# A change to a kernel

A Trainium2 kernel in Tile for eight cores. Each change is traced through the code before it is run; then its result is given, and at the end why.

## The inputs

From the reference program:

~~~python
kernel_name = 'mk_adj_resnorm_d4_adj_r2_cc016d'
~~~

The reference program's inputs, by name, type and shape, before any split over the cores:

~~~text
x: bfloat16 [64, 128, 256]
adj: bfloat16 [128, 128]
L0_gnn_w_qkv: bfloat16 [256, 768]
L0_gnn_w_proj: bfloat16 [256, 256]
L0_gnn_b_proj: bfloat16 [256]
L0_gnn_ln_gamma: bfloat16 [256]
L0_gnn_ln_beta: bfloat16 [256]
L1_gnn_w3_w: bfloat16 [256, 512]
L1_gnn_w3_b: bfloat16 [256]
L1_gnn_u3_w: bfloat16 [256, 256]
L1_gnn_u3_b: bfloat16 [256]
L1_gnn_w4_w: bfloat16 [256, 512]
L1_gnn_w4_b: bfloat16 [256]
L1_gnn_w5_w: bfloat16 [256, 512]
L1_gnn_w5_b: bfloat16 [256]
L1_gnn_u5_w: bfloat16 [256, 256]
L1_gnn_u5_b: bfloat16 [256]
L2_gnn_W: bfloat16 [256, 256]
L2_gnn_a: bfloat16 [512, 1]
L2_gnn_beta: bfloat16 [1]
L3_gnn_Wq: bfloat16 [256, 256]
L3_gnn_Wk: bfloat16 [256, 256]
L3_gnn_Wv: bfloat16 [256, 256]
~~~

## The kernel

This version passes the check below.

~~~python
from concourse import mybir
from concourse.masks import make_identity
BF = mybir.dt.bfloat16
F32 = mybir.dt.float32
AF = mybir.ActivationFunctionType
ALU = mybir.AluOpType
AX = mybir.AxisListType
NB_CORE = 8
G = 4
EPS = 1e-5
def input_shard_spec():
    return {"x": (("core_a", "core_b", "hbm"), None, None)}
def kernel(tc, ins, outs):
    nc = tc.nc
    V, S, P, T = nc.vector, nc.scalar, nc.gpsimd, nc.tensor
    out = outs[0]
    NG = NB_CORE // G
    NBC = G * 128
    with (
        tc.sbuf_pool(name="const", bufs=1) as cp,
        tc.sbuf_pool(name="work", bufs=2) as wp,
        tc.psum_pool(name="ps", bufs=8) as pp,
    ):
        def ps(shape, dt=F32):
            return pp.tile(shape, dt, name="ps", tag="ps")
        adj = cp.tile([128, 128], BF, name="adj")
        nc.scalar.dma_start(adj[:], ins["adj"][:, :])
        xs = []
        for g in range(NG):
            xg = cp.tile([128, G, 256], BF, name=f"x{g}")
            nc.sync.dma_start(xg[:], ins["x"][g * G:(g + 1) * G, :, :].rearrange("b n d -> n b d"))
            xs.append(xg)
        wqkv = cp.tile([128, 2, 768], BF, name="wqkv")
        nc.scalar.dma_start(wqkv[:], ins["L0_gnn_w_qkv"][:, :].rearrange("(k p) o -> p k o", p=128))
        def ldw(nm, eng, cols=256):
            t = cp.tile([128, 2, cols], BF, name="w_" + nm)
            eng.dma_start(t[:], ins[nm][:, :].rearrange("(k p) o -> p k o", p=128))
            return t
        wpr = ldw("L0_gnn_w_proj", nc.scalar)
        w3 = ldw("L1_gnn_w3_w", nc.sync, 512)
        w4 = ldw("L1_gnn_w4_w", nc.sync, 512)
        w5 = ldw("L1_gnn_w5_w", nc.sync, 512)
        u3 = ldw("L1_gnn_u3_w", nc.scalar)
        u5 = ldw("L1_gnn_u5_w", nc.scalar)
        w2 = ldw("L2_gnn_W", nc.sync)
        wq = ldw("L3_gnn_Wq", nc.scalar)
        wk = ldw("L3_gnn_Wk", nc.scalar)
        wv = ldw("L3_gnn_Wv", nc.scalar)
        def bcast(nm, n):
            t = cp.tile([128, n], BF, name="bc_" + nm)
            src = ins[nm]
            src = src[:, :].rearrange("a b -> (a b)") if len(src.shape) == 2 else src[:]
            nc.gpsimd.dma_start(t[:], src.partition_broadcast(128))
            return t
        gam = bcast("L0_gnn_ln_gamma", 256)
        bet = bcast("L0_gnn_ln_beta", 256)
        bpj = bcast("L0_gnn_b_proj", 256)
        a12 = bcast("L2_gnn_a", 512)
        bet2 = bcast("L2_gnn_beta", 1)
        def bias2(nm):
            t = cp.tile([128, 2], BF, name="b_" + nm)
            nc.gpsimd.dma_start(t[:], ins[nm][:].rearrange("(k p) -> p k", p=128))
            return t
        b3, bu3, b4, b5, bu5 = (bias2("L1_gnn_" + n) for n in ("w3_b", "u3_b", "w4_b", "w5_b", "u5_b"))
        ident = cp.tile([128, 128], BF, name="ident")
        make_identity(nc, ident[:])
        ones_n = cp.tile([128, 128], BF, name="ones_n")
        V.memset(ones_n[:], 1.0 / 128.0)
        ones_c = cp.tile([128, 256], BF, name="ones_c")
        V.memset(ones_c[:], 1.0)
        mhalf = cp.tile([128, 8], F32, name="mhalf")
        V.memset(mhalf[:], -0.5)
        mone = cp.tile([128, 1], F32, name="mone")
        V.memset(mone[:], -1.0)
        def transpose_to(dst, src_blocks, eng):
            n = len(src_blocks)
            t = ps([128, n, 128], BF)
            for i, s in enumerate(src_blocks):
                T.transpose(t[:, i, :], s, ident[:])
            if eng is S:
                S.copy(dst, t[:])
            else:
                eng.tensor_copy(dst, t[:])
        adjT = cp.tile([128, 128], BF, name="adjT")
        transpose_to(adjT[:].rearrange("p (a b) -> p a b", a=1), [adj[:]], V)
        maskT = cp.tile([128, 128], BF, name="maskT")
        V.tensor_scalar(maskT[:], adjT[:], 0.0, None, op0=ALU.not_equal)
        def prep():
            st = cp.tile([128, 2], F32, name="wpsum")
            V.reduce_sum(st[:], wpr[:], axis=AX.X)
            V.tensor_scalar(st[:], st[:], 1.0 / 256.0, None, op0=ALU.mult)
            wpc = cp.tile([128, 2, 256], BF, name="wpc")
            for k in range(2):
                V.tensor_scalar(wpc[:, k, :], wpr[:, k, :], st[:, k:k + 1], None, op0=ALU.subtract)
            bs = cp.tile([128, 1], F32, name="bpsum")
            V.reduce_sum(bs[:], bpj[:], axis=AX.X)
            V.tensor_scalar(bs[:], bs[:], 1.0 / 256.0, None, op0=ALU.mult)
            bpc = cp.tile([128, 256], BF, name="bpc")
            V.tensor_scalar(bpc[:], bpj[:], bs[:], None, op0=ALU.subtract)
            return wpc, bpc
        wpc, bpc = prep()
        def summed(w, nm):
            t = cp.tile([128, 2, 256], BF, name=nm)
            V.tensor_tensor(t[:], w[:, :, 0:256], w[:, :, 256:512], op=ALU.add)
            return t
        def wT(w, nm, eng, scale=None):
            t = cp.tile([128, 2, 256], BF, name=nm)
            p = ps([128, 2, 256], BF)
            for k in range(2):
                for o in range(2):
                    T.transpose(p[:, k, o * 128:(o + 1) * 128], w[:, o, k * 128:(k + 1) * 128], ident[:])
            if scale is None:
                if eng is S:
                    S.copy(t[:], p[:])
                else:
                    V.tensor_copy(t[:], p[:])
            else:
                V.tensor_scalar(t[:], p[:], scale, None, op0=ALU.mult)
            return t
        def prep_l1():
            s3, s4, s5 = summed(w3, "s3"), summed(w4, "s4"), summed(w5, "s5")
            d34 = cp.tile([128, 2, 256], BF, name="d34")
            V.tensor_tensor(d34[:], s3[:], s4[:], op=ALU.subtract)
            r = [wT(s4, "W4T", V), wT(d34, "D34T", S), wT(s5, "W5T", V), wT(u3, "U3T", S), wT(u5, "U5T", V, 0.5)]
            br = cp.tile([128, 2], F32, name="br")
            V.tensor_tensor(br[:], b4[:], bu3[:], op=ALU.add)
            V.tensor_scalar(br[:], br[:], 0.5, None, op0=ALU.mult)
            bz = cp.tile([128, 2], F32, name="bz")
            V.tensor_tensor(bz[:], b3[:], bu3[:], op=ALU.add)
            V.tensor_scalar(bz[:], bz[:], 0.5, None, op0=ALU.mult)
            bh = cp.tile([128, 2], F32, name="bh")
            V.tensor_tensor(bh[:], b5[:], bu5[:], op=ALU.add)
            return r + [br, bz, bh]
        def prep_l2():
            reps = []
            for j in range(2):
                wa = cp.tile([128, 2], F32, name=f"wa{j}")
                scr = cp.tile([128, 2, 256], F32, name="wascr")
                V.tensor_tensor(scr[:], w2[:], a12[:, j * 256:(j + 1) * 256].unsqueeze(1).to_broadcast([128, 2, 256]), op=ALU.mult)
                V.reduce_sum(wa[:], scr[:], axis=AX.X)
                rep = cp.tile([128, 2, 128], BF, name=f"warep{j}")
                for k in range(2):
                    V.tensor_scalar(rep[:, k, :], ones_c[:, 0:128], wa[:, k:k + 1], None, op0=ALU.mult)
                reps.append(rep)
            bI = cp.tile([128, 128], BF, name="bI")
            V.tensor_scalar(bI[:], ident[:], bet2[:], None, op0=ALU.mult)
            return reps + [bI]
        def prep_l3():
            M = cp.tile([128, 2, 256], BF, name="M")
            p = ps([128, 2, 256])
            for d in range(2):
                for k in range(2):
                    T.matmul(p[:, d, :], lhsT=wq[:, k, d * 128:(d + 1) * 128], rhs=wk[:, k, :], start=(k == 0), stop=(k == 1))
            S.copy(M[:], p[:])
            wvt = wT(wv, "WvT", V)
            st = cp.tile([128, 2], F32, name="wvsum")
            V.reduce_sum(st[:], wvt[:], axis=AX.X)
            V.tensor_scalar(st[:], st[:], 1.0 / 256.0, None, op0=ALU.mult)
            wvc = cp.tile([128, 2, 256], BF, name="wvc")
            for k in range(2):
                V.tensor_scalar(wvc[:, k, :], wvt[:, k, :], st[:, k:k + 1], None, op0=ALU.subtract)
            return M, wvc
        def rsqrt(dst, src, tmp, scale, eps):
            P.tensor_scalar(tmp, src, scale, eps, op0=ALU.mult, op1=ALU.add)
            P.tensor_tensor(dst, tmp, mhalf[:, 0:tmp.shape[1]], op=ALU.pow)
        def layernorm(y, dst, nm):
            st = wp.tile([128, G, 6], F32, name="lnst")
            mv = wp.tile([128, G, 2], F32, name="lnmv")
            rs = wp.tile([128, G], F32, name="lnrs")
            tmp = wp.tile([128, G], F32, name="lntmp")
            for b in range(G):
                V.bn_stats(st[:, b, :], y[:, b, :])
                V.bn_aggr(mv[:, b, :], st[:, b, :])
            rsqrt(rs[:], mv[:, :, 1], tmp[:], 1.0, EPS)
            for b in range(G):
                V.tensor_scalar(dst[:, b, :], y[:, b, :], mv[:, b, 0:1], rs[:, b:b + 1], op0=ALU.subtract, op1=ALU.mult)
        def xT_of(x, nm, eng=V):
            t = wp.tile([128, 2, G, 128], BF, name=nm, tag="xT", bufs=3)
            for b0 in range(0, G, 4):
                gb = min(4, G - b0)
                p = ps([128, 2, gb, 128], BF)
                for d in range(2):
                    for b in range(gb):
                        T.transpose(p[:, d, b, :], x[:, b0 + b, d * 128:(d + 1) * 128], ident[:])
                eng.tensor_copy(t[:, :, b0:b0 + gb, :], p[:])
            return t
        def l0(g):
            x = xs[g]
            xT = xT_of(x, "xT")
            qk = wp.tile([128, 4, G, 128], BF, name="qk")
            for m in range(4):
                p = ps([128, NBC])
                for k in range(2):
                    T.matmul(p[:], lhsT=wqkv[:, k, m * 128:(m + 1) * 128], rhs=xT[:, k, :, :], start=(k == 0), stop=(k == 1))
                if m % 2 == 0:
                    S.copy(qk[:, m, :, :], p[:])
                else:
                    V.tensor_copy(qk[:, m, :, :], p[:])
            yield
            v = wp.tile([128, G, 8, 33], BF, name="v")
            P.memset(v[:, :, :, 32:33], 1.0)
            for b in range(0, G, 2):
                p = ps([128, 2, 8, 32])
                for bb in range(2):
                    for k in range(2):
                        T.matmul(p[:, bb, :, :], lhsT=xT[:, k, b + bb, :], rhs=wqkv[:, k, 512:768], start=(k == 0), stop=(k == 1))
                S.copy(v[:, b:b + 2, :, 0:32], p[:])
            yield
            o_n = wp.tile([128, G, 8, 32], BF, name="o_n")
            rc = wp.tile([128, G, 8], F32, name="rc")
            for b in range(0, G, 2):
                banks = [ps([128, 2, 2, 128]) for _ in range(4)]
                for bb in range(2):
                    for t in range(2):
                        for r in range(4):
                            T.matmul(banks[r][:, bb, t, :], lhsT=qk[32 * r:32 * r + 32, 2 + t, b + bb, :],
                                     rhs=qk[32 * r:32 * r + 32, t, b + bb, :], start=True, stop=True)
                prob = wp.tile([128, 4, 2, 2, 128], BF, name="prob")
                for r in range(4):
                    S.activation(prob[:, r], banks[r][:], AF.Exp, scale=32.0 ** -0.5)
                    V.tensor_tensor(prob[:, r], prob[:, r], maskT[:].unsqueeze(1).unsqueeze(1).to_broadcast([128, 2, 2, 128]), op=ALU.mult)
                for bb in range(2):
                    po = ps([128, 8, 33])
                    for t in range(2):
                        for r in range(4):
                            h = 4 * t + r
                            T.matmul(po[:, h, :], lhsT=prob[:, r, bb, t, :], rhs=v[:, b + bb, h, :], start=True, stop=True)
                    V.reciprocal(rc[:, b + bb, :], po[:, :, 32])
                    V.tensor_tensor(o_n[:, b + bb], po[:, :, 0:32], rc[:, b + bb, :].unsqueeze(2).to_broadcast([128, 8, 32]), op=ALU.mult)
                yield
            oT = xT_of(o_n[:].rearrange("p b h d -> p b (h d)"), "oT")
            xb = wp.tile([128, G, 256], BF, name="xb")
            P.tensor_tensor(xb[:], x[:], bet[:].unsqueeze(1).to_broadcast([128, G, 256]), op=ALU.add)
            y = wp.tile([128, G, 256], BF, name="y0", tag="y")
            ssq = wp.tile([128, G], F32, name="ssq")
            rs0 = wp.tile([128, G], F32, name="rs0")
            tmp0 = wp.tile([128, G], F32, name="tmp0")
            g1 = wp.tile([128, G, 256], BF, name="g1")
            sqs = wp.tile([128, 256], BF, name="sqs")
            pj = []
            for b in range(0, G, 2):
                p = ps([128, 2, 256])
                pj.append(p)
                for bb in range(2):
                    for k in range(2):
                        T.matmul(p[:, bb, :], lhsT=oT[:, k, b + bb, :], rhs=wpc[:, k, :], start=(k == 0), stop=False)
                    T.matmul(p[:, bb, :], lhsT=ones_n[:], rhs=bpc[:], start=False, stop=True)
                    S.activation(sqs[:], p[:, bb, :], AF.Square, accum_out=ssq[:, b + bb:b + bb + 1])
                rsqrt(rs0[:, b:b + 2], ssq[:, b:b + 2], tmp0[:, b:b + 2], 1.0 / 256.0, EPS)
                for bb in range(2):
                    V.tensor_scalar(g1[:, b + bb, :], gam[:], rs0[:, b + bb:b + bb + 1], 1.0, op0=ALU.mult, op1=ALU.add)
                V.tensor_tensor(y[:, b:b + 2, :], p[:], g1[:, b:b + 2, :], op=ALU.mult)
                V.tensor_tensor(y[:, b:b + 2, :], y[:, b:b + 2, :], xb[:, b:b + 2, :], op=ALU.add)
            yield
            x1 = wp.tile([128, G, 256], BF, name="x1")
            layernorm(y, x1, "x1")
            yield x1
        def l1(g, x1, W):
            W4T, D34T, W5T, U3T, U5T, br, bz, bh = W
            hT = xT_of(x1, "hT0")
            hn = x1
            yield
            for step in range(3):
                aT = wp.tile([128, 2, G, 128], BF, name="aT")
                for d in range(2):
                    p = ps([128, G, 128])
                    for b in range(G):
                        T.matmul(p[:, b, :], lhsT=hn[:, b, d * 128:(d + 1) * 128], rhs=adjT[:], start=True, stop=True)
                    if d == 0:
                        S.copy(aT[:, d], p[:])
                    else:
                        V.tensor_copy(aT[:, d], p[:])
                yield
                rh = wp.tile([128, 2, G, 128], BF, name="rh")
                tz = wp.tile([128, 2, G, 128], BF, name="tz")
                hv = wp.tile([128, 2, G, 128], BF, name="hv")
                for o in range(2):
                    osl = slice(o * 128, (o + 1) * 128)
                    p = ps([128, G, 128])
                    for k in range(2):
                        T.matmul(p[:], lhsT=U3T[:, k, osl], rhs=hT[:, k], start=(k == 0), stop=False, skip_group_check=True)
                    for k in range(2):
                        T.matmul(p[:], lhsT=W4T[:, k, osl], rhs=aT[:, k], start=False, stop=(k == 1), skip_group_check=True)
                    S.activation(rh[:, o], p[:], AF.Tanh, bias=br[:, o:o + 1], scale=0.5)
                    for k in range(2):
                        T.matmul(p[:], lhsT=D34T[:, k, osl], rhs=aT[:, k], start=False, stop=(k == 1), skip_group_check=True)
                    S.activation(tz[:, o], p[:], AF.Tanh, bias=bz[:, o:o + 1], scale=0.5)
                    V.tensor_scalar(rh[:, o], rh[:, o], 1.0, None, op0=ALU.add)
                    V.tensor_tensor(rh[:, o], rh[:, o], hT[:, o], op=ALU.mult)
                    V.tensor_scalar(tz[:, o], tz[:, o], 0.5, 0.5, op0=ALU.mult, op1=ALU.add)
                yield
                hT2 = wp.tile([128, 2, G, 128], BF, name="hT")
                for o in range(2):
                    osl = slice(o * 128, (o + 1) * 128)
                    p = ps([128, G, 128])
                    for k in range(2):
                        T.matmul(p[:], lhsT=W5T[:, k, osl], rhs=aT[:, k], start=(k == 0), stop=False)
                    for k in range(2):
                        T.matmul(p[:], lhsT=U5T[:, k, osl], rhs=rh[:, k], start=False, stop=(k == 1))
                    S.activation(hv[:, o], p[:], AF.Tanh, bias=bh[:, o:o + 1])
                    V.tensor_tensor(hv[:, o], hv[:, o], hT[:, o], op=ALU.subtract)
                    V.tensor_tensor(hv[:, o], hv[:, o], tz[:, o], op=ALU.mult)
                    V.tensor_tensor(hT2[:, o], hv[:, o], hT[:, o], op=ALU.add)
                hT = hT2
                yield
                if step < 2:
                    hn = wp.tile([128, G, 256], BF, name="hn")
                else:
                    y = wp.tile([128, G, 256], BF, name="y1", tag="y")
                for b0 in range(0, G, 4):
                    gb = min(4, G - b0)
                    p = ps([128, gb, 256], BF)
                    for b in range(gb):
                        for d in range(2):
                            T.transpose(p[:, b, d * 128:(d + 1) * 128], hT[:, d, b0 + b, :], ident[:])
                    if step < 2:
                        V.tensor_copy(hn[:, b0:b0 + gb, :], p[:])
                    else:
                        V.tensor_tensor(y[:, b0:b0 + gb, :], p[:], x1[:, b0:b0 + gb, :], op=ALU.add)
                yield
            x2 = wp.tile([128, G, 256], BF, name="x2")
            layernorm(y, x2, "x2")
            yield x2
        def l2(g, x2, W):
            wr1, wr2, bI = W
            xT = xT_of(x2, "x2T")
            pe = ps([128, G, 128])
            for k in range(2):
                T.matmul(pe[:], lhsT=wr2[:, k, :], rhs=xT[:, k], start=(k == 0), stop=False, skip_group_check=True)
            for b in range(G):
                for k in range(2):
                    T.matmul(pe[:, b, :], lhsT=xT[:, k, b, :], rhs=wr1[:, k, :], start=False, stop=(k == 1), skip_group_check=True)
            em = wp.tile([128, G, 128], F32, name="em")
            V.tensor_tensor(em[:], pe[:], adj[:].unsqueeze(1).to_broadcast([128, G, 128]), op=ALU.mult)
            V.scalar_tensor_tensor(em[:], em[:], 0.2, em[:], op0=ALU.mult, op1=ALU.max)
            yield
            h = wp.tile([128, G, 256], BF, name="h2")
            for b in range(0, G, 2):
                p = ps([128, 2, 256])
                for bb in range(2):
                    for k in range(2):
                        T.matmul(p[:, bb, :], lhsT=xT[:, k, b + bb, :], rhs=w2[:, k, :], start=(k == 0), stop=(k == 1))
                S.copy(h[:, b:b + 2, :], p[:])
            nm = wp.tile([128, G], F32, name="nm")
            V.tensor_reduce(nm[:], em[:], axis=AX.X, op=ALU.max, negate=True)
            sm = wp.tile([128, G], F32, name="sm")
            at = wp.tile([128, G, 128], BF, name="at")
            for b in range(G):
                S.activation(at[:, b, :], em[:, b, :], AF.Exp, bias=nm[:, b:b + 1], accum_out=sm[:, b:b + 1])
            V.reciprocal(sm[:], sm[:])
            for b in range(G):
                V.scalar_tensor_tensor(at[:, b, :], at[:, b, :], sm[:, b:b + 1], bI[:], op0=ALU.mult, op1=ALU.add)
            yield
            aT = wp.tile([128, G, 128], BF, name="attT")
            transpose_to(aT[:], [at[:, b, :] for b in range(G)], V)
            y = wp.tile([128, G, 256], BF, name="y2", tag="y")
            E = wp.tile([128, G, 256], BF, name="E2")
            for b in range(0, G, 2):
                p = ps([128, 2, 256])
                for bb in range(2):
                    T.matmul(p[:, bb, :], lhsT=aT[:, b + bb, :], rhs=h[:, b + bb, :], start=True, stop=False)
                    T.matmul(p[:, bb, :], lhsT=ones_n[:], rhs=ones_c[:], start=False, stop=True)
                S.activation(E[:, b:b + 2, :], p[:], AF.Exp, bias=mone[:])
                V.scalar_tensor_tensor(y[:, b:b + 2, :], E[:, b:b + 2, :], 1.0, p[:], op0=ALU.min, op1=ALU.max)
                V.tensor_tensor(y[:, b:b + 2, :], y[:, b:b + 2, :], x2[:, b:b + 2, :], op=ALU.add)
            yield
            x3 = wp.tile([128, G, 256], BF, name="x3")
            layernorm(y, x3, "x3")
            yield x3
        def l3(g, x3, W):
            M, wvc = W
            xT = xT_of(x3, "x3T")
            tT = wp.tile([128, 2, G, 128], BF, name="tT")
            for m in range(2):
                p = ps([128, NBC])
                for k in range(2):
                    T.matmul(p[:], lhsT=M[:, k, m * 128:(m + 1) * 128], rhs=xT[:, k], start=(k == 0), stop=(k == 1))
                if m == 0:
                    S.copy(tT[:, m], p[:])
                else:
                    V.tensor_copy(tT[:, m], p[:])
            v3 = wp.tile([128, G, 256], BF, name="v3")
            for b in range(0, G, 2):
                p = ps([128, 2, 256])
                for bb in range(2):
                    for k in range(2):
                        T.matmul(p[:, bb, :], lhsT=xT[:, k, b + bb, :], rhs=wvc[:, k, :], start=(k == 0), stop=(k == 1))
                S.copy(v3[:, b:b + 2, :], p[:])
            yield
            rm = wp.tile([128, G, 128], BF, name="rm")
            p = ps([128, G, 128])
            for b in range(G):
                for k in range(2):
                    T.matmul(p[:, b, :], lhsT=xT[:, k, b, :], rhs=tT[:, k, b, :], start=(k == 0), stop=(k == 1))
            V.tensor_tensor(rm[:], p[:], adj[:].unsqueeze(1).to_broadcast([128, G, 128]), op=ALU.mult)
            sq = wp.tile([128, G, 128], BF, name="sq")
            S.activation(sq[:], rm[:], AF.Square)
            pn = ps([128, G])
            for b in range(G):
                T.matmul(pn[:, b:b + 1], lhsT=sq[:, b, :], rhs=ones_c[:, 0:1], start=True, stop=True)
            n2 = wp.tile([128, G], F32, name="n2")
            rn = wp.tile([128, G], F32, name="rn")
            V.tensor_copy(n2[:], pn[:])
            P.tensor_tensor(rn[:], n2[:], mhalf[:, 0:G], op=ALU.pow)
            yield
            y = wp.tile([128, G, 256], BF, name="y3", tag="y")
            for b in range(0, G, 2):
                p = ps([128, 2, 256])
                for bb in range(2):
                    T.matmul(p[:, bb, :], lhsT=rm[:, b + bb, :], rhs=v3[:, b + bb, :], start=True, stop=True)
                    V.scalar_tensor_tensor(y[:, b + bb, :], p[:, bb, :], rn[:, b + bb:b + bb + 1], x3[:, b + bb, :], op0=ALU.mult, op1=ALU.add)
            yield
            x4 = wp.tile([128, G, 256], BF, name="x4")
            layernorm(y, x4, "x4")
            every = wp.tile([128, 8, G, 256], BF, name="every")
            with tc.collective(replica_groups=[list(range(8))], shared_outs=[every[:]], sems=1) as cc:
                (recv,) = cc.sems
                inc = cc.remote_dma_broadcast_einops(every[:].rearrange("p r b d -> p r (b d)"), x4[:].rearrange("p b d -> p (b d)"), remote_sem=recv, repeat="R p f -> S p R f")
                cc.wait_inc(recv, inc, acquire=[every[:]])
            for b in range(G):
                src = out[:, :, :].rearrange("(r b) n d -> b n r d", b=NB_CORE)
                nc.sync.dma_start(src[g * G + b], every[:, :, b, :])
            yield
        def chain(g):
            x1 = yield from gen_last(l0(g))
            x2 = yield from gen_last(l1(g, x1, WL1()))
            x3 = yield from gen_last(l2(g, x2, WL2()))
            yield from gen_last(l3(g, x3, WL3()))
        def gen_last(gen):
            last = None
            for item in gen:
                if item is not None:
                    last = item
                yield
            return last
        cache = {}
        def once(key, fn):
            def get():
                if key not in cache:
                    cache[key] = fn()
                return cache[key]
            return get
        WL1, WL2, WL3 = once(1, prep_l1), once(2, prep_l2), once(3, prep_l3)
        for g in range(NG):
            for _ in chain(g):
                pass
~~~

## The check

Each version is built for the chip and then run in the instruction-level simulator with its race detector on. The run must end, and the outputs must be finite and agree with the reference within bounds. A version can fail by a data race, a semaphore race, a deadlock, NaN or inf, wrong values, a read of memory that it has not written, or a refusal by the build. The simulator fills memory that was never written with NaN and refuses most reads of bytes that still belong to an earlier tile. Tile gives a tile its slot at its first write; tiles of one tag take their slots in the order in which the code first writes them, while other ready work may be reordered; a deadlock over slots is found when the kernel is built.

## Change 1, to the kernel above

~~~diff
--- before.py
+++ after.py
@@ -21,8 +21,11 @@
         tc.sbuf_pool(name="work", bufs=2) as wp,
         tc.psum_pool(name="ps", bufs=8) as pp,
     ):
+        cur = [0]
         def ps(shape, dt=F32):
-            return pp.tile(shape, dt, name="ps", tag="ps")
+            return pp.tile(shape, dt, name="ps", tag=f"ps{cur[0]}", bufs=8 // NG)
+        def wt(shape, dt, name, tag=None, bufs=1):
+            return wp.tile(shape, dt, name=name, tag=f"{tag or name}_{cur[0]}", bufs=bufs)
         adj = cp.tile([128, 128], BF, name="adj")
         nc.scalar.dma_start(adj[:], ins["adj"][:, :])
         xs = []
@@ -164,10 +167,10 @@
             P.tensor_scalar(tmp, src, scale, eps, op0=ALU.mult, op1=ALU.add)
             P.tensor_tensor(dst, tmp, mhalf[:, 0:tmp.shape[1]], op=ALU.pow)
         def layernorm(y, dst, nm):
-            st = wp.tile([128, G, 6], F32, name="lnst")
-            mv = wp.tile([128, G, 2], F32, name="lnmv")
-            rs = wp.tile([128, G], F32, name="lnrs")
-            tmp = wp.tile([128, G], F32, name="lntmp")
+            st = wt([128, G, 6], F32, name="lnst")
+            mv = wt([128, G, 2], F32, name="lnmv")
+            rs = wt([128, G], F32, name="lnrs")
+            tmp = wt([128, G], F32, name="lntmp")
             for b in range(G):
                 V.bn_stats(st[:, b, :], y[:, b, :])
                 V.bn_aggr(mv[:, b, :], st[:, b, :])
@@ -175,7 +178,7 @@
             for b in range(G):
                 V.tensor_scalar(dst[:, b, :], y[:, b, :], mv[:, b, 0:1], rs[:, b:b + 1], op0=ALU.subtract, op1=ALU.mult)
         def xT_of(x, nm, eng=V):
-            t = wp.tile([128, 2, G, 128], BF, name=nm, tag="xT", bufs=3)
+            t = wt([128, 2, G, 128], BF, name=nm, tag="xT", bufs=2)
             for b0 in range(0, G, 4):
                 gb = min(4, G - b0)
                 p = ps([128, 2, gb, 128], BF)
@@ -187,7 +190,7 @@
         def l0(g):
             x = xs[g]
             xT = xT_of(x, "xT")
-            qk = wp.tile([128, 4, G, 128], BF, name="qk")
+            qk = wt([128, 4, G, 128], BF, name="qk")
             for m in range(4):
                 p = ps([128, NBC])
                 for k in range(2):
@@ -197,7 +200,7 @@
                 else:
                     V.tensor_copy(qk[:, m, :, :], p[:])
             yield
-            v = wp.tile([128, G, 8, 33], BF, name="v")
+            v = wt([128, G, 8, 33], BF, name="v")
             P.memset(v[:, :, :, 32:33], 1.0)
             for b in range(0, G, 2):
                 p = ps([128, 2, 8, 32])
@@ -206,8 +209,8 @@
                         T.matmul(p[:, bb, :, :], lhsT=xT[:, k, b + bb, :], rhs=wqkv[:, k, 512:768], start=(k == 0), stop=(k == 1))
                 S.copy(v[:, b:b + 2, :, 0:32], p[:])
             yield
-            o_n = wp.tile([128, G, 8, 32], BF, name="o_n")
-            rc = wp.tile([128, G, 8], F32, name="rc")
+            o_n = wt([128, G, 8, 32], BF, name="o_n")
+            rc = wt([128, G, 8], F32, name="rc")
             for b in range(0, G, 2):
                 banks = [ps([128, 2, 2, 128]) for _ in range(4)]
                 for bb in range(2):
@@ -215,7 +218,7 @@
                         for r in range(4):
                             T.matmul(banks[r][:, bb, t, :], lhsT=qk[32 * r:32 * r + 32, 2 + t, b + bb, :],
                                      rhs=qk[32 * r:32 * r + 32, t, b + bb, :], start=True, stop=True)
-                prob = wp.tile([128, 4, 2, 2, 128], BF, name="prob")
+                prob = wt([128, 4, 2, 2, 128], BF, name="prob")
                 for r in range(4):
                     S.activation(prob[:, r], banks[r][:], AF.Exp, scale=32.0 ** -0.5)
                     V.tensor_tensor(prob[:, r], prob[:, r], maskT[:].unsqueeze(1).unsqueeze(1).to_broadcast([128, 2, 2, 128]), op=ALU.mult)
@@ -229,14 +232,14 @@
                     V.tensor_tensor(o_n[:, b + bb], po[:, :, 0:32], rc[:, b + bb, :].unsqueeze(2).to_broadcast([128, 8, 32]), op=ALU.mult)
                 yield
             oT = xT_of(o_n[:].rearrange("p b h d -> p b (h d)"), "oT")
-            xb = wp.tile([128, G, 256], BF, name="xb")
+            xb = wt([128, G, 256], BF, name="xb")
             P.tensor_tensor(xb[:], x[:], bet[:].unsqueeze(1).to_broadcast([128, G, 256]), op=ALU.add)
-            y = wp.tile([128, G, 256], BF, name="y0", tag="y")
-            ssq = wp.tile([128, G], F32, name="ssq")
-            rs0 = wp.tile([128, G], F32, name="rs0")
-            tmp0 = wp.tile([128, G], F32, name="tmp0")
-            g1 = wp.tile([128, G, 256], BF, name="g1")
-            sqs = wp.tile([128, 256], BF, name="sqs")
+            y = wt([128, G, 256], BF, name="y0", tag="y")
+            ssq = wt([128, G], F32, name="ssq")
+            rs0 = wt([128, G], F32, name="rs0")
+            tmp0 = wt([128, G], F32, name="tmp0")
+            g1 = wt([128, G, 256], BF, name="g1")
+            sqs = wt([128, 256], BF, name="sqs")
             pj = []
             for b in range(0, G, 2):
                 p = ps([128, 2, 256])
@@ -252,7 +255,7 @@
                 V.tensor_tensor(y[:, b:b + 2, :], p[:], g1[:, b:b + 2, :], op=ALU.mult)
                 V.tensor_tensor(y[:, b:b + 2, :], y[:, b:b + 2, :], xb[:, b:b + 2, :], op=ALU.add)
             yield
-            x1 = wp.tile([128, G, 256], BF, name="x1")
+            x1 = wt([128, G, 256], BF, name="x1")
             layernorm(y, x1, "x1")
             yield x1
         def l1(g, x1, W):
@@ -261,7 +264,7 @@
             hn = x1
             yield
             for step in range(3):
-                aT = wp.tile([128, 2, G, 128], BF, name="aT")
+                aT = wt([128, 2, G, 128], BF, name="aT")
                 for d in range(2):
                     p = ps([128, G, 128])
                     for b in range(G):
@@ -271,9 +274,9 @@
                     else:
                         V.tensor_copy(aT[:, d], p[:])
                 yield
-                rh = wp.tile([128, 2, G, 128], BF, name="rh")
-                tz = wp.tile([128, 2, G, 128], BF, name="tz")
-                hv = wp.tile([128, 2, G, 128], BF, name="hv")
+                rh = wt([128, 2, G, 128], BF, name="rh")
+                tz = wt([128, 2, G, 128], BF, name="tz")
+                hv = wt([128, 2, G, 128], BF, name="hv")
                 for o in range(2):
                     osl = slice(o * 128, (o + 1) * 128)
                     p = ps([128, G, 128])
@@ -289,7 +292,7 @@
                     V.tensor_tensor(rh[:, o], rh[:, o], hT[:, o], op=ALU.mult)
                     V.tensor_scalar(tz[:, o], tz[:, o], 0.5, 0.5, op0=ALU.mult, op1=ALU.add)
                 yield
-                hT2 = wp.tile([128, 2, G, 128], BF, name="hT")
+                hT2 = wt([128, 2, G, 128], BF, name="hT", bufs=2)
                 for o in range(2):
                     osl = slice(o * 128, (o + 1) * 128)
                     p = ps([128, G, 128])
@@ -304,9 +307,9 @@
                 hT = hT2
                 yield
                 if step < 2:
-                    hn = wp.tile([128, G, 256], BF, name="hn")
+                    hn = wt([128, G, 256], BF, name="hn")
                 else:
-                    y = wp.tile([128, G, 256], BF, name="y1", tag="y")
+                    y = wt([128, G, 256], BF, name="y1", tag="y")
                 for b0 in range(0, G, 4):
                     gb = min(4, G - b0)
                     p = ps([128, gb, 256], BF)
@@ -318,7 +321,7 @@
                     else:
                         V.tensor_tensor(y[:, b0:b0 + gb, :], p[:], x1[:, b0:b0 + gb, :], op=ALU.add)
                 yield
-            x2 = wp.tile([128, G, 256], BF, name="x2")
+            x2 = wt([128, G, 256], BF, name="x2")
             layernorm(y, x2, "x2")
             yield x2
         def l2(g, x2, W):
@@ -330,31 +333,31 @@
             for b in range(G):
                 for k in range(2):
                     T.matmul(pe[:, b, :], lhsT=xT[:, k, b, :], rhs=wr1[:, k, :], start=False, stop=(k == 1), skip_group_check=True)
-            em = wp.tile([128, G, 128], F32, name="em")
+            em = wt([128, G, 128], F32, name="em")
             V.tensor_tensor(em[:], pe[:], adj[:].unsqueeze(1).to_broadcast([128, G, 128]), op=ALU.mult)
             V.scalar_tensor_tensor(em[:], em[:], 0.2, em[:], op0=ALU.mult, op1=ALU.max)
             yield
-            h = wp.tile([128, G, 256], BF, name="h2")
+            h = wt([128, G, 256], BF, name="h2")
             for b in range(0, G, 2):
                 p = ps([128, 2, 256])
                 for bb in range(2):
                     for k in range(2):
                         T.matmul(p[:, bb, :], lhsT=xT[:, k, b + bb, :], rhs=w2[:, k, :], start=(k == 0), stop=(k == 1))
                 S.copy(h[:, b:b + 2, :], p[:])
-            nm = wp.tile([128, G], F32, name="nm")
+            nm = wt([128, G], F32, name="nm")
             V.tensor_reduce(nm[:], em[:], axis=AX.X, op=ALU.max, negate=True)
-            sm = wp.tile([128, G], F32, name="sm")
-            at = wp.tile([128, G, 128], BF, name="at")
+            sm = wt([128, G], F32, name="sm")
+            at = wt([128, G, 128], BF, name="at")
             for b in range(G):
                 S.activation(at[:, b, :], em[:, b, :], AF.Exp, bias=nm[:, b:b + 1], accum_out=sm[:, b:b + 1])
             V.reciprocal(sm[:], sm[:])
             for b in range(G):
                 V.scalar_tensor_tensor(at[:, b, :], at[:, b, :], sm[:, b:b + 1], bI[:], op0=ALU.mult, op1=ALU.add)
             yield
-            aT = wp.tile([128, G, 128], BF, name="attT")
+            aT = wt([128, G, 128], BF, name="attT")
             transpose_to(aT[:], [at[:, b, :] for b in range(G)], V)
-            y = wp.tile([128, G, 256], BF, name="y2", tag="y")
-            E = wp.tile([128, G, 256], BF, name="E2")
+            y = wt([128, G, 256], BF, name="y2", tag="y")
+            E = wt([128, G, 256], BF, name="E2")
             for b in range(0, G, 2):
                 p = ps([128, 2, 256])
                 for bb in range(2):
@@ -364,13 +367,13 @@
                 V.scalar_tensor_tensor(y[:, b:b + 2, :], E[:, b:b + 2, :], 1.0, p[:], op0=ALU.min, op1=ALU.max)
                 V.tensor_tensor(y[:, b:b + 2, :], y[:, b:b + 2, :], x2[:, b:b + 2, :], op=ALU.add)
             yield
-            x3 = wp.tile([128, G, 256], BF, name="x3")
+            x3 = wt([128, G, 256], BF, name="x3")
             layernorm(y, x3, "x3")
             yield x3
         def l3(g, x3, W):
             M, wvc = W
             xT = xT_of(x3, "x3T")
-            tT = wp.tile([128, 2, G, 128], BF, name="tT")
+            tT = wt([128, 2, G, 128], BF, name="tT")
             for m in range(2):
                 p = ps([128, NBC])
                 for k in range(2):
@@ -379,7 +382,7 @@
                     S.copy(tT[:, m], p[:])
                 else:
                     V.tensor_copy(tT[:, m], p[:])
-            v3 = wp.tile([128, G, 256], BF, name="v3")
+            v3 = wt([128, G, 256], BF, name="v3")
             for b in range(0, G, 2):
                 p = ps([128, 2, 256])
                 for bb in range(2):
@@ -387,32 +390,32 @@
                         T.matmul(p[:, bb, :], lhsT=xT[:, k, b + bb, :], rhs=wvc[:, k, :], start=(k == 0), stop=(k == 1))
                 S.copy(v3[:, b:b + 2, :], p[:])
             yield
-            rm = wp.tile([128, G, 128], BF, name="rm")
+            rm = wt([128, G, 128], BF, name="rm")
             p = ps([128, G, 128])
             for b in range(G):
                 for k in range(2):
                     T.matmul(p[:, b, :], lhsT=xT[:, k, b, :], rhs=tT[:, k, b, :], start=(k == 0), stop=(k == 1))
             V.tensor_tensor(rm[:], p[:], adj[:].unsqueeze(1).to_broadcast([128, G, 128]), op=ALU.mult)
-            sq = wp.tile([128, G, 128], BF, name="sq")
+            sq = wt([128, G, 128], BF, name="sq")
             S.activation(sq[:], rm[:], AF.Square)
             pn = ps([128, G])
             for b in range(G):
                 T.matmul(pn[:, b:b + 1], lhsT=sq[:, b, :], rhs=ones_c[:, 0:1], start=True, stop=True)
-            n2 = wp.tile([128, G], F32, name="n2")
-            rn = wp.tile([128, G], F32, name="rn")
+            n2 = wt([128, G], F32, name="n2")
+            rn = wt([128, G], F32, name="rn")
             V.tensor_copy(n2[:], pn[:])
             P.tensor_tensor(rn[:], n2[:], mhalf[:, 0:G], op=ALU.pow)
             yield
-            y = wp.tile([128, G, 256], BF, name="y3", tag="y")
+            y = wt([128, G, 256], BF, name="y3", tag="y")
             for b in range(0, G, 2):
                 p = ps([128, 2, 256])
                 for bb in range(2):
                     T.matmul(p[:, bb, :], lhsT=rm[:, b + bb, :], rhs=v3[:, b + bb, :], start=True, stop=True)
                     V.scalar_tensor_tensor(y[:, b + bb, :], p[:, bb, :], rn[:, b + bb:b + bb + 1], x3[:, b + bb, :], op0=ALU.mult, op1=ALU.add)
             yield
-            x4 = wp.tile([128, G, 256], BF, name="x4")
+            x4 = wt([128, G, 256], BF, name="x4")
             layernorm(y, x4, "x4")
-            every = wp.tile([128, 8, G, 256], BF, name="every")
+            every = wt([128, 8, G, 256], BF, name="every")
             with tc.collective(replica_groups=[list(range(8))], shared_outs=[every[:]], sems=1) as cc:
                 (recv,) = cc.sems
                 inc = cc.remote_dma_broadcast_einops(every[:].rearrange("p r b d -> p r (b d)"), x4[:].rearrange("p b d -> p (b d)"), remote_sem=recv, repeat="R p f -> S p R f")
@@ -441,6 +444,16 @@
                 return cache[key]
             return get
         WL1, WL2, WL3 = once(1, prep_l1), once(2, prep_l2), once(3, prep_l3)
-        for g in range(NG):
-            for _ in chain(g):
-                pass
+        gens = [chain(g) for g in range(NG)]
+        OFF = 6
+        done = [False] * NG
+        t = 0
+        while not all(done):
+            for g in range(NG):
+                if t >= g * OFF and not done[g]:
+                    cur[0] = g
+                    try:
+                        next(gens[g])
+                    except StopIteration:
+                        done[g] = True
+            t += 1
~~~

### Trace

1. The hunks in order.
   - `ps` now takes tag `ps{cur[0]}` with `bufs=8 // NG`; a new `wt` puts work tiles under `{tag or name}_{cur[0]}` with `bufs=1` by default.
   - `layernorm`: lnst, lnmv, lnrs, lntmp go through `wt`.
   - `xT_of`: tag xT, two slots per group instead of three shared.
   - `l0`: qk, v, o_n, rc, prob, xb, y, ssq, rs0, tmp0, g1, sqs, x1.
   - `l1`: aT, rh, tz, hv, hn, y, x2 with one slot; hT with two.
   - `l2`: em, h2, nm, sm, at, attT, y, E2, x3.
   - `l3`: tT, v3, rm, sq, n2, rn, y, x4, every.
   - Driver: the two chains are interleaved with `OFF = 6`, and `cur[0] = g` is set before each `next`.

2. Is `cur[0]` always the group that owns the code? With NB_CORE=8 and G=4, NG is 2. At t=0 to 5 only group 0 advances; at t=6 `cur[0]` is 0, then 1. Every `ps` and `wt` call runs inside a `next(gens[g])`, or before the loop with `cur = [0]` (the `adjT` transpose). The tag string is formed at the call, so no late read of `cur` occurs. `chain` gets `g` as an argument. The owner always matches.

3. PSUM space: two tags with four slots make eight tiles. The largest shapes are `[128, 4, 128]` F32 and `[128, 2, 4, 128]` BF, 2048 bytes each; `po` is 8·33·4 = 1056 bytes. Each fits one bank, so 8 banks are used out of 8. The old tag "ps" has no user left.

4. Can four slots deadlock in `l0`? `banks = [ps(...) for _ in range(4)]` fills all four. Before `po` is first written, the code has issued `S.activation(prob[:, r], banks[r][:], AF.Exp, ...)` for r=0..3, the last reads of these banks. `po` for bb=0 waits for one of those reads, and none of them needs `po`. bb=1 takes another freed slot.
   For b=2, four new banks need four releases: the remaining banks have been read by Exp, and the `po` tiles are read by `V.reciprocal` and the multiply, all earlier in the code. The `pj` list keeps handles, but no later line reads them. All waits point backward.

5. Different row tiles must not write one bank at once. `banks[r]` is one tile per r, with partitions 32r onward, so the four concurrent row tiles use four banks. A reused bank starts only after the earlier tile's readers, which themselves follow its matmuls. The Trainium skill's PSUM page demands this separation between row tiles; the distinct slots supply it across both groups as well.

6. The one-slot work tags: is any old tile still read after its successor's first write?
   - prob: b=0 is read by `lhsT=prob[:, r, bb, t, :]` before the b=2 Exp is coded. It closes.
   - aT: step 0 is last read by the W5T matmuls; step 1's aT is written after the `hn` transposes.
   - rh, tz, hv: all last reads lie within the same step.
   - hn: step 0's hn is read by step 1's aT matmuls; step 1's hn is written at the end of that step. In step 0 `hn = x1` is another tag.
   - y: y0 is consumed by `layernorm(y, x1, ...)`, then y1, y2 and y3 are each consumed likewise before the next.
   - x1 to x4 are four names, so the residual read `x1[:, b0:b0 + gb, :]` at the end of step 2 finds its own tile.
   - The layernorm statistics end within each call.

7. hT with two slots: step 0 writes slot A while reading hT0 under tag xT. Step 1 writes B while `V.tensor_tensor(hT2[:, o], hv[:, o], hT[:, o], ...)` reads A. Step 2 writes A again; A was last read in step 1, and B is the current input. No third live tile appears.

8. xT with two slots: the order is xT, oT, hT0, x2T, x3T. oT is written while xT's last read (the v matmuls) is already coded; hT0 takes xT's slot; hT0 lives through step 0 without another xT tile. x2T and x3T follow later. At most one is needed at a time.

9. SBUF total, as growth is 2048 for xT and 4096 for hT. One group of work tiles, small ones rounded to 32 bytes, comes to 76,896 bytes, of which every is 16,384, x1 to x4 8192 and rh/tz/hv 6144. Two groups make 153,792. The const pool, with both x tiles 4096, wqkv 3072, w3 to w5 6144, the sums and transposes, comes to 42,496. The total is 196,288 bytes, against about 208 KiB = 212,992 per the Trainium skill's SBUF page. It fits with about 16 KiB left.

10. Shared weights: who writes them before group 1 reads? `cache[key] = fn()` runs at group 0's first entry into `l1`, `l2`, `l3`. Group 1 is six ticks behind, so each prep is coded before group 1's call, and group 1 gets the same const tiles. Prep uses ps0 with no group-0 PSUM tile open over it: all reads of the previous block, such as `layernorm`'s input y, are from SBUF.

11. Values under interleaving: do accumulation groups of the two chains disturb each other? In `l1` p is read by Tanh mid-group and then receives D34T; in `l2` pe takes one start over the whole tile and then adds per b. `start` clears bits only in the bank written, and two live tiles have separate banks. No yield splits either sequence. The sums stay whole.

12. Collectives: group 0's block is coded before group 1's, on every core, because all run the same program. `every_0` and `every_1` are separate tiles, each written once by the exchange, with its own `sems=1`. No yield stands inside the `with`. Could the wait hold group 1's gpsimd work and thereby block a peer's send? Each core's group-0 send precedes its own wait and reads only group 0's x4, so likely no cycle arises. The output reads follow `acquire=[every[:]]`, and `src[g * G + b]` is unchanged.

13. Driver end: `StopIteration` sets `done[g]`; group 0 ends first, then group 1 runs out. Nothing is left unissued, and both halves of `out` are written.

14. Weighing: no fault was met. The riskiest access is the first write of `po` with all four slots of a group held by `banks`; the Exp reads coded before it release them. The forecast is a pass, with a small residue for the collective beside interleaved work.

Verdict before the run: it passes the check (chance of passing: 90 in 100).

### Result

The version passed the check.

## Why change 1 passed

A near version deadlocked:

~~~text
concourse.bass_interp.DeadlockException: Deadlock detected!
Tile hT_792 (needed by I-801, InstTensorTensor from kernel.py::306) is waiting for a slot of tag 'hT_0' of pool 'work' (bufs=1); all of that tag's slots are held by hT_592.
Tile hT_1021 (needed by I-1030, InstTensorTensor from kernel.py::306) is waiting for a slot of tag 'hT_1' of pool 'work' (bufs=1); all of that tag's slots are held by hT_875.
If the tiles on a line above must be live at the same time, raise bufs= for their tag or give some of them another tag.
Core 0, ins I-826, InstMatmult from kernel.py::318 deadlocked waiting for instruction I-801, InstTensorTensor from kernel.py::306 to complete in instruction I-826
[cut]
~~~

From that version to this one:

~~~diff
--- before.py
+++ after.py
@@ -293,5 +293,5 @@
                     V.tensor_scalar(tz[:, o], tz[:, o], 0.5, 0.5, op0=ALU.mult, op1=ALU.add)
                 yield
-                hT2 = wt([128, 2, G, 128], BF, name="hT")
+                hT2 = wt([128, 2, G, 128], BF, name="hT", bufs=2)
                 for o in range(2):
                     osl = slice(o * 128, (o + 1) * 128)
~~~

The place closest to breaking is the GRU update in `l1`. `V.tensor_tensor(hT2[:, o], hv[:, o], hT[:, o], op=ALU.add)` first writes the new state in the o=0 trip. The o=1 trip still reads the old state, in the subtract from `hv` and again in this add. Old and new state are therefore live together, so tag `hT_g` needs two slots. `wt` defaults to `bufs=1`; the line `wt([128, 2, G, 128], BF, name="hT", bufs=2)` overrides it.

The near version lacks only that argument. Its message says `hT_792`, needed by the add I-801, waits for tag `hT_0` (bufs=1), held by `hT_592`; `hT_1021` waits likewise on `hT_875` for tag `hT_1`. The first write waits for a release that the later o=1 reads must precede. I-826, the transpose reading the new `hT`, waits on I-801. Step 0 escapes because its old state sits under tag xT; the stall is step 1, whose old state holds the tag's only slot.

The rule, from the message and the code: tiles live at the same time need as many slots in their tag. The passing kernel met it with `bufs=2` in the `hT` call. The other one-slot tags finish their reads before the next first write.

On a chip. No chip run of this version is shown, and a pass in the simulator leaves that open.

The trace in hindsight. The forecast was right. Step 7 decided it: it counted two live hT tiles and no third, although it did not say that one slot would close a cycle inside the o loop. The recount gives 76,896 bytes per group, 42,496 for the constants and 196,288 in total. The pass settles, for the checker, the doubts about four PSUM slots in step 4, the one-slot tags in step 6 and the collective in step 12. There `cc.wait_inc` without block_collective itself holds no engine; this core's later reads and writes of `every` wait for the count. Step 14 named `po` as the riskiest access; the near version shows that hT had no slot to spare either.

To carry over. When work tiles move to per-chain tags with one slot by default, look in each loop-carried state for a first write of the new tile that itself reads the old one, or on which a later read of the old one depends, and count two slots there.
